# A change to a kernel

A Trainium2 kernel in raw Bass. Each change is traced through the code before it is run; then its result is given, and at the end why.

## The inputs

From the reference program:

~~~python
kernel_name = 'mk_decoder_postln_d1_seqx_r8_0cf0f8'
~~~

The reference program's inputs, by name, type and shape:

~~~text
x: float32 [4, 256, 256]
ctx_2048: float32 [4, 256, 256]
mask_Bx1xS2_ff0: float32 [4, 1, 256]
L0_attn_Wqkv: float32 [768, 256]
L0_attn_b_qkv: float32 [768]
L0_attn_Wout: float32 [256, 256]
L0_attn_b_out: float32 [256]
L0_ffn_w_fc: float32 [640, 256]
L0_ffn_w_proj: float32 [256, 640]
~~~

## The kernel

This version passes the check below. Parts that the changes do not touch are left out, as marked.

~~~python
from contextlib import ExitStack
import numpy as np
import concourse.bass as bass
from concourse import mybir
F32 = mybir.dt.float32
BF16 = mybir.dt.bfloat16
FP16 = mybir.dt.float16
I32 = mybir.dt.int32
ALU = mybir.AluOpType
ACT = mybir.ActivationFunctionType
AX = mybir.AxisListType
P = 128
B, S, D, H = 4, 256, 256, 16
HD = D // H
T = B * S
TB = T // P
DC = D // P
F = 640
FC = F // P
HALF = T // 2
HC = P // HD
PAIRS = H // 2
GROUPS = H // 4
PRODUCTS = [(0, 0), (0, 1), (1, 0), (1, 1), (0, 2), (2, 0)]
ROW_BIAS = HD * len(PRODUCTS)
ROW_MAX = ROW_BIAS + 3
ROWS = ROW_MAX + 3
TRI = P + 2 * P
MASKED = -1.0e9
LN_EPS = 1e-5
FP8_MAX = 448.0
FP8_EPS = 1e-12
EXPONENT = 0x7F800000
FP8_SMALLEST = 2.0 ** -6
H_SCALE = 0.25
BANK_SM, BANK_ST, BANK_O, BANK_Y = 0, 4, 6, 7
F1_BANKS = (6, 7, 0, 1)
P_SLOTS = 8
def decoder_kernel(nc, x_nat, x_tr, ctx_in, mask_in, w_qk, b_qk, w_v, b_v, w_out, b_out, w_fc, w_proj,
                   alibi, out):
    es = ExitStack()
    with es:
        def sb(name, shape, dt=F32):
            return es.enter_context(nc.sbuf_tensor(name, shape, dt))
        def sem(name):
            return es.enter_context(nc.semaphore(name))
        xT = sb("xT", [P, DC, T])
        x_res = sb("x_res", [P, TB, D])
# ... lines 49 to 54 left out
        wfc = sb("wfc", [P, DC, F])
        wpj = sb("wpj", [P, FC, D])
        wfc_t = sb("wfc_t", [P, DC, F], FP16)
        wpj_t = sb("wpj_t", [P, FC, D], FP16)
        w_low = sb("w_low", [P, FC * D], FP16)
        kv_ctx = sb("kv_ctx", [P, TB, D])
# ... lines 61 to 63 left out
        ident = sb("ident", [P, P], BF16)
        ident_f = sb("ident_f", [P, P])
        mask_qk = sb("mask_qk", [P, 2, P], BF16)
        mask_kq = sb("mask_kq", [P, 2, P], BF16)
# ... lines 68 to 70 left out
        stack_q = sb("stack_q", [P, B * H * S], BF16)
        stack_k = sb("stack_k", [P, B * H * S], BF16)
        v_nat = sb("v_nat", [P, TB, D])
        v_b = sb("v_b", [P, 2, H, 2 * HD])
        negm3 = sb("negm3", [P, H, 3])
        negm = sb("negm", [P, 2, H])
        negm_r = sb("negm_r", [P, 2, 2, H])
        negm_p = sb("negm_p", [P, 2, P // H, H], BF16)
        negm_T = sb("negm_T", [3 * H, S], BF16)
        pT = sb("pT", [P, P_SLOTS, TRI])
        o_raw = sb("o_raw", [P, GROUPS, S])
        rden = sb("rden", [P, 2, H])
# ... lines 83 to 91 left out
        sc = sb("sc", [P, 32])
# ... lines 93 to 111 left out
        magic = xT[:].rearrange("p c (a n) -> p (c a) n", n=D)
        xy = kv_ctx
        ps = es.enter_context(nc.psum_tensor("ps", [P, 8, 512], F32))
        ld = {n: sem("ld_" + n) for n in (
            "xT0", "xT1", "wqk", "bqk", "x", "wv", "bv", "bo", "wo", "wfc", "wpj", "ctx", "mask")}
        consts = sem("consts")
        pool_step = sem("pool_step")
        xres_done = sem("xres_done")
# ... lines 120 to 124 left out
        v_mm, v_done, vb_done = sem("v_mm"), sem("v_done"), sem("vb_done")
        smax_mm, smax_red, mparts, mT_mm, mT_done, mrows = (sem(n) for n in (
            "smax_mm", "smax_red", "mparts", "mT_mm", "mT_done", "mrows"))
        st_mm, exp_done, pv_mm, o_copied = sem("st_mm"), sem("exp_done"), sem("pv_mm"), sem("o_copied")
        ot_mm, rden_done, o_done, oT_mm, oT_done, y_mm, r1_done = (sem(n) for n in (
            "ot_mm", "rden_done", "o_done", "oT_mm", "oT_done", "y_mm", "r1_done"))
        stat_done, aggr_done = sem("stat_done"), sem("aggr_done")
# ... lines 132 to 137 left out
        kvq_done, tern_done, ctx_scaled, kv_scaled, kv_clipped, kv_magic = (sem(n) for n in (
            "kvq_done", "tern_done", "ctx_scaled", "kv_scaled", "kv_clipped", "kv_magic"))
# ... lines 140 to 145 left out
        stored = sem("stored")
        def wait(eng, s, value):
            if isinstance(value, int) and value <= 0:
                return
            eng.wait_ge(s, value)
        def cols(b, i, first, count):
            at = (b * H + i) * S + first
            return slice(at, at + count) if isinstance(b, int) else bass.ds(at, count)
        def blocks(b):
            return slice(2 * b, 2 * b + 2) if isinstance(b, int) else bass.ds(2 * b, 2)
        def block(b, i):
            return slice(2 * b + i, 2 * b + i + 1) if isinstance(b, int) else bass.ds(2 * b + i, 1)
        def diag(bank):
            return ps[:, bank, :].rearrange("p (a c) -> p a c", c=2 * P)[:, :, 0:P]
        units = [(half, j) for half in range(2) for j in range(4)]
        def unit_part(n, i):
            half, j = units[n]
            return parts[:, i, j // 2, 2 * half:2 * half + 2, (j % 2) * S:(j % 2 + 1) * S]
        def head(i):
            return HC * (i % 2) + i // 2
        blk_ctx = es.enter_context(nc.Block())
        @blk_ctx.sync
        def _(sp):
# ... lines 169 to 175 left out
            for b in range(B):
                for qk, stack in ((0, stack_q), (1, stack_k)):
                    sp.wait_ge(qk_p2, 4 * (b // 2) + 2 * qk + 2)
                    for g, pair in enumerate(PRODUCTS):
                        sp.dma_start(stack[HD * g:HD * (g + 1), cols(b, 0, 0, H * S)],
                                     parts[:, pair[qk], qk, b, :]).then_inc(stacked[b], 16)
            sp.dma_start(maskb[:], mask_in.rearrange("b a n -> (a b) n").partition_broadcast(P))\
                .then_inc(ld["mask"], 16)
            def max_rows(b):
                sp.wait_ge(mT_done, b + 1)
                sp.dma_start(stack_q[ROW_MAX:ROW_MAX + 3, cols(b, 0, 0, H * S)], negm_T[:]).then_inc(mrows, 16)
            for b in range(B):
                max_rows(b)
            out_v = out.rearrange("b (c p) n -> p (b c) n", p=P)
            for n in range(B):
                sp.wait_ge(y_done, 2 * n + 2)
                sp.dma_start(out_v[:, 2 * n:2 * n + 2, :], y_out[:, 2 * n:2 * n + 2, :]).then_inc(stored, 16)
            sp.wait_ge(stored, 16 * (TB // 2))
        @blk_ctx.gpsimd
        def _(pool):
            steps = [0]
            def step(ins):
                steps[0] += 1
                ins.then_inc(pool_step, 1)
                pool.wait_ge(pool_step, steps[0])
            nc.gpsimd.memset(ones_b[:], 1.0).then_inc(consts, 1)
            nc.gpsimd.memset(v_b[:], 1.0)
            nc.gpsimd.memset(expo[:], -0.5)
            nc.gpsimd.memset(negm_p[:], 0.0)
            nc.gpsimd.memset(ident_f[:], 0.0)
            nc.gpsimd.memset(mask_qk[:], 0.0)
            step(nc.gpsimd.memset(mask_kq[:], 0.0))
            nc.gpsimd.affine_select(out=ident_f[:], in_=ident_f[:], compare_op=ALU.not_equal, fill=1.0,
                                    base=0, pattern=[[-1, P]], channel_multiplier=1)
            nc.gpsimd.affine_select(out=mask_qk[:], in_=mask_qk[:], compare_op=ALU.is_ge, fill=MASKED,
                                    base=0, pattern=[[0, 2], [-1, P]], channel_multiplier=1)
            step(nc.gpsimd.affine_select(out=mask_kq[:], in_=mask_kq[:], compare_op=ALU.is_ge, fill=MASKED,
                                         base=0, pattern=[[0, 2], [1, P]], channel_multiplier=-1))
            nc.gpsimd.tensor_copy(ident[:], ident_f[:]).then_inc(consts, 1)
            for stack, row in ((stack_q, ROW_BIAS), (stack_k, ROW_MAX)):
                pool.dma_start(stack[row:row + 3, :].rearrange("p (a t) -> p a t", a=B * H // 4),
# ... lines 217 to 233 left out
            step(nc.gpsimd.tensor_tensor(out=sc[:, 23:24], in0=sc[:, 22:23], in1=sc[:, 15:16], op=ALU.mult))
            nc.gpsimd.tensor_scalar(sc[:, 24:25], sc[:, 23:24], H_SCALE ** -2, None, ALU.mult)\
                .then_inc(tern_done, 1)
            def ternarise(i):
                w2, wt2 = ((wfc, wfc_t), (wpj, wpj_t))[i]
                w2, wt2 = w2[:].rearrange("p a n -> p (a n)"), wt2[:].rearrange("p a n -> p (a n)")
                nc.gpsimd.tensor_scalar(w_low[:], w2, sc[:, 18 + i:19 + i], None, ALU.is_lt)
                step(nc.gpsimd.tensor_scalar(wt2, w2, sc[:, 16 + i:17 + i], None, ALU.is_gt))
                nc.gpsimd.tensor_tensor(out=wt2, in0=wt2, in1=w_low[:], op=ALU.subtract).then_inc(tern_done, 1)
            def copy_values(b):
                wait(pool, pv_mm, b * GROUPS)
                nc.gpsimd.tensor_copy(v_b[:, :, :, 0:HD],
                                      v_nat[:, blocks(b), :].rearrange("p k (h d) -> p k h d", h=H))\
                    .then_inc(vb_done, 1)
            def rstds(n):
                pool.wait_ge(aggr_done, 2 * n + 2)
                side = 0 if n < B else n % 2
                nc.gpsimd.tensor_scalar(ve[:, side, :], mv[:, side, :, 1], LN_EPS, None, ALU.add)\
                    .then_inc(ve_done, 1)
                pool.wait_ge(ve_done, n + 1)
                nc.gpsimd.tensor_tensor(out=rstd[:, side, :], in0=ve[:, side, :], in1=expo[:],
                                        op=ALU.pow).then_inc(rstd_done, 1)
            def add_mask(b):
                pool.wait_ge(x1_done, 2 * b + 2)
                nc.gpsimd.tensor_tensor(out=x1m[:, 2 * b:2 * b + 2, :], in0=x1[:, 2 * b:2 * b + 2, :],
                                        in1=maskb[:, b, :].unsqueeze(1).to_broadcast([P, 2, D]),
                                        op=ALU.add).then_inc(x1m_done, 1)
            pool.wait_ge(v_done, 4)
            copy_values(0)
            for n in range(B):
                pool.wait_ge(kv_scaled, n + 1)
                k2 = kv_ctx[:, 2 * n:2 * n + 2, :]
                nc.gpsimd.tensor_scalar(k2, k2, FP8_MAX, -FP8_MAX, ALU.min, ALU.max).then_inc(kv_clipped, 1)
            def round_context(n):
                pool.wait_ge(kv_magic, n + 1)
                k2, m2 = kv_ctx[:, 2 * n:2 * n + 2, :], magic[:, 2 * n:2 * n + 2, :]
                step(nc.gpsimd.tensor_tensor(out=k2, in0=k2, in1=m2, op=ALU.add))
                nc.gpsimd.tensor_tensor(out=kv_q[:, 2 * n:2 * n + 2, :], in0=k2, in1=m2, op=ALU.subtract)\
                    .then_inc(kvq_done, 1)
            ternarise(0)
            copy_values(1)
            round_context(0)
            round_context(1)
            pool.wait_ge(ld["mask"], 16)
            rstds(0)
            add_mask(0)
            copy_values(2)
            round_context(2)
            round_context(3)
            rstds(1)
            add_mask(1)
            copy_values(3)
            ternarise(1)
            rstds(2)
            add_mask(2)
            rstds(3)
            pool.wait_ge(x_max, 1)
            nc.gpsimd.partition_all_reduce(sc[:, 11:12], sc[:, 10:11], P, bass.bass_isa.ReduceOp.max)\
                .then_inc(x_all, 1)
            add_mask(3)
            for n in range(B, 3 * B):
                rstds(n)
        @blk_ctx.scalar
        def _(act):
            act.dma_start(bqk[:], b_qk).then_inc(ld["bqk"], 16)
            act.dma_start(wv[:], w_v.rearrange("(c p) n -> p c n", p=P)).then_inc(ld["wv"], 16)
            act.dma_start(bv[:], b_v.partition_broadcast(P)).then_inc(ld["bv"], 16)
# ... lines 301 to 313 left out
            def sum_weights(w, col):
                nc.scalar.activation(pT[:].rearrange("p a n -> p (a n)")[:, 0:FC * D],
                                     w[:].rearrange("p a n -> p (a n)"), ACT.Abs,
                                     accum_out=sc[:, col:col + 1]).then_inc(wsum, 1)
# ... lines 318 to 330 left out
            def exps(b, p):
                for i in (2 * p, 2 * p + 1):
                    act.wait_ge(st_mm, b * H + i + 1)
                    if i % 4 == 0:
                        wait(act, pv_mm, b * GROUPS + i // 4 - 1)
                    nc.scalar.activation(pT[:, i % P_SLOTS, :], ps[:, BANK_ST + i % 2, 0:TRI], ACT.Exp)\
                        .then_inc(exp_done, 1)
            def copy_o(b, i):
                act.wait_ge(pv_mm, b * GROUPS + 2 * i + 2)
                wait(act, ot_mm, b * 2)
                nc.scalar.activation(o_raw[:, 2 * i:2 * i + 2, :].rearrange("p g q -> p (g q)"),
                                     ps[:, BANK_O, :], ACT.Copy).then_inc(o_copied, 1)
            def copy_oT(b):
                act.wait_ge(oT_mm, b + 1)
                wait(act, y_mm, b)
                nc.scalar.activation(oT[:].rearrange("p c q -> p (c q)"), ps[:, BANK_Y, :], ACT.Copy)\
                    .then_inc(oT_done, 1)
            def copy_max(b):
                act.wait_ge(mT_mm, b + 1)
                wait(act, mrows, b * 16)
                nc.scalar.activation(negm_T[:], ps[0:3 * H, BANK_Y, 0:P].bitcast(BF16), ACT.Copy)\
                    .then_inc(mT_done, 1)
            def body(b, prev, nxt):
                for p in range(PAIRS):
                    exps(b, p)
                    if p == 0 and prev:
                        copy_o(b - 1, 1)
                    if p == 4 and prev:
                        copy_oT(b - 1)
                    if p == 5:
                        copy_o(b, 0)
                    if p == 6 and nxt:
                        copy_max(b + 1)
            copy_max(0)
            body(0, False, True)
            with act.Fori(1, B - 1) as b:
                body(b, True, True)
# ... lines 368 to 374 left out
            def x2_high(n):
                act.wait_ge(x2T_mm, n + 1)
                nc.scalar.activation(x2_hi[:, :, n * S:(n + 1) * S],
                                     ps[:, 4 + n % 2, :].rearrange("p (c t) -> p c t", c=DC), ACT.Copy)\
                    .then_inc(x2hi_done, 1)
# ... lines 380 to 396 left out
        def _(dve):
            v = nc.vector
            steps = [0]
            def step(ins):
                steps[0] += 1
                ins.then_inc(dve_step, 1)
                dve.wait_ge(dve_step, steps[0])
            dve.wait_ge(ld["bqk"], 16)
            v.tensor_scalar(bqk[:, 0:2], bqk[:, 0:2], HD ** -0.5, None, ALU.mult).then_inc(bq_done, 1)
            def qk_parts(n):
                t3, r3 = (a[:, n % 2, :].rearrange("p (b t) -> p b t", b=2) for a in (qk_t, qk_r))
                dve.wait_ge(qk_p0, n + 1)
                v.tensor_tensor(out=r3, in0=t3, in1=unit_part(n, 0), op=ALU.subtract).then_inc(qk_r1, 1)
                dve.wait_ge(qk_r1, n + 1)
                v.tensor_copy(unit_part(n, 1), r3).then_inc(qk_p1, 1)
                dve.wait_ge(qk_p1, n + 1)
                v.tensor_tensor(out=unit_part(n, 2), in0=r3, in1=unit_part(n, 1), op=ALU.subtract)\
                    .then_inc(qk_p2, 1)
# ... lines 415 to 422 left out
            def fp8_scale(amax, scale, inverse):
                step(v.tensor_scalar(sc[:, 20:21], amax, FP8_EPS, None, ALU.max))
                step(v.reciprocal(sc[:, 21:22], sc[:, 20:21]))
                v.tensor_scalar(inverse, sc[:, 20:21], 1.0 / FP8_MAX, None, ALU.mult)
                return v.tensor_scalar(scale, sc[:, 21:22], FP8_MAX, None, ALU.mult)
            def rounding(dst, y):
                step(v.tensor_scalar(dst.bitcast(I32), y.bitcast(I32), EXPONENT, None, ALU.bitwise_and))
                return v.tensor_scalar(dst, dst, FP8_SMALLEST, 1.5 * 2.0 ** 20, ALU.max, ALU.mult)
# ... lines 431 to 437 left out
            dve.wait_ge(ctx_all, 1)
            fp8_scale(sc[:, 1:2], sc[:, 8:9], sc[:, 9:10]).then_inc(ctx_scaled, 1)
            def row_max(b, p):
                dve.wait_ge(smax_mm, b * PAIRS + p + 1)
                if p == 0:
                    wait(dve, mparts, b * 7)
                bank = BANK_SM + 2 * (p % 2)
                v.tensor_reduce(negm3[:, 2 * p:2 * p + 2, :],
                                ps[:, bank:bank + 2, 0:TRI].rearrange("p e (a k) -> p e a k", k=P), AX.X, ALU.max,
                                negate=True).then_inc(smax_red, 1)
            def max_parts(b):
                dve.wait_ge(smax_red, (b + 1) * PAIRS)
                wait(dve, mT_mm, b)
                if isinstance(b, int) and b == 0:
                    dve.wait_ge(consts, 2)
                v.tensor_copy(negm[:, 0, :], negm3[:, :, 0]).then_inc(mparts, 1)
                v.tensor_tensor(out=negm[:, 1, :], in0=negm3[:, :, 1], in1=negm3[:, :, 2], op=ALU.min)\
                    .then_inc(mparts, 1)
                dve.wait_ge(mparts, b * 7 + 2)
                v.tensor_copy(negm_p[:, :, 0, :], negm[:]).then_inc(mparts, 1)
                dve.wait_ge(mparts, b * 7 + 3)
                v.tensor_tensor(out=negm_r[:, 0, :, :], in0=negm[:], in1=negm_p[:, :, 0, :], op=ALU.subtract)\
                    .then_inc(mparts, 1)
                dve.wait_ge(mparts, b * 7 + 4)
                v.tensor_copy(negm_p[:, :, 1, :], negm_r[:, 0, :, :]).then_inc(mparts, 1)
                dve.wait_ge(mparts, b * 7 + 5)
                v.tensor_tensor(out=negm_r[:, 1, :, :], in0=negm_r[:, 0, :, :], in1=negm_p[:, :, 1, :],
                                op=ALU.subtract).then_inc(mparts, 1)
                dve.wait_ge(mparts, b * 7 + 6)
                v.tensor_copy(negm_p[:, :, 2, :], negm_r[:, 1, :, :]).then_inc(mparts, 1)
            def normalise(b, i):
                dve.wait_ge(ot_mm, 2 * b + i + 1)
                wait(dve, oT_mm, b)
                heads = ps[:, BANK_Y, :].rearrange("p (h d) -> p h d", d=2 * HD)
                v.reciprocal(rden[:, i, :].unsqueeze(2), heads[:, :, HD:HD + 1]).then_inc(rden_done, 1)
                dve.wait_ge(rden_done, 2 * b + i + 1)
                for c in range(DC):
                    last = v.tensor_tensor(out=o_nrm[:, i, c * P:(c + 1) * P].rearrange("p (h d) -> p h d", d=HD),
                                           in0=heads[:, c:H:DC, 0:HD],
                                           in1=rden[:, i, c:H:DC].unsqueeze(2).to_broadcast([P, HC, HD]),
                                           op=ALU.mult)
                last.then_inc(o_done, 1)
            def add_residual(b):
                dve.wait_ge(y_mm, b + 1)
                if isinstance(b, int) and b == 0:
                    dve.wait_ge(xres_done, 1)
                v.tensor_tensor(out=r1[:, blocks(b), :], in0=ps[:, BANK_Y, :].rearrange("p (k n) -> p k n", k=2),
                                in1=x_res[:, blocks(b), :], op=ALU.add).then_inc(r1_done, 1)
                statistics(lambda i: r1[:, block(b, i), :], b, 0, r1_done, b + 1)
            def statistics(rows, n, parity, summed, count):
                dve.wait_ge(summed, 1)
                dve.wait_ge(summed, count)
                wait(dve, aggr_done, 2 * n)
                for i in range(2):
                    v.bn_stats(stats[:, i, :], rows(i)).then_inc(stat_done, 1)
                for i in range(2):
                    dve.wait_ge(stat_done, 1)
                    dve.wait_ge(stat_done, 2 * n + i + 1)
                    v.bn_aggr(mv[:, parity, i, :], stats[:, i, :]).then_inc(aggr_done, 1)
            def first_norm(b):
                dve.wait_ge(rstd_done, b + 1)
                for i in range(2):
                    v.tensor_scalar(x1[:, block(b, i), :], r1[:, block(b, i), :], mv[:, 0, i, 0:1],
                                    rstd[:, 0, i:i + 1], ALU.subtract, ALU.mult).then_inc(x1_done, 1)
                dve.wait_ge(x1_done, 2 * b + 2)
                v.tensor_reduce(amax[:, b:b + 1] if isinstance(b, int) else amax[:, bass.ds(b, 1)],
                                x1[:, blocks(b), :], AX.XY, ALU.max, apply_absolute_value=True).then_inc(b_max, 1)
            def body(b, prev, nxt):
                for p in range(PAIRS):
                    if nxt:
                        row_max(b + 1, p)
                    if prev and p in (2, 4):
                        normalise(b - 1, p // 2 - 1)
                if nxt:
                    max_parts(b + 1)
                if prev:
                    add_residual(b - 1)
                    first_norm(b - 1)
            for p in range(PAIRS):
                row_max(0, p)
                if p % 2 == 0:
                    qk_parts(4 + p // 2)
            max_parts(0)
            for n in range(B):
                dve.wait_ge(kv_clipped, n + 1)
                rounding(magic[:, 2 * n:2 * n + 2, :], kv_ctx[:, 2 * n:2 * n + 2, :]).then_inc(kv_magic, 1)
            body(0, False, True)
            with dve.Fori(1, B - 1) as b:
                body(b, True, True)
            body(B - 1, True, False)
            normalise(B - 1, 0)
# ... lines 529 to 537 left out
            def unit(a, n):
                return a[:, 2 * n:2 * n + 2, :].rearrange("p a n -> p (a n)")
# ... lines 540 to 546 left out
            def turned(n):
                dve.wait_ge(xqT_mm, n + 1)
                v.tensor_scalar(x_qT[:, :, n * S:(n + 1) * S],
                                ps[:, n % 2, 0:S].bitcast(BF16).rearrange("p (c t) -> p c t", c=DC),
                                -FP8_MAX, None, ALU.max).then_inc(xqT_done, 1)
# ... lines 552 to 563 left out
            def x2_low(n):
                dve.wait_ge(x2hi_done, n + 1)
                v.tensor_tensor(out=x2_lo[:, :, n * S:(n + 1) * S],
                                in0=ps[:, 4 + n % 2, :].rearrange("p (c t) -> p c t", c=DC),
                                in1=x2_hi[:, :, n * S:(n + 1) * S], op=ALU.subtract).then_inc(x2lo_done, 1)
# ... lines 569 to 579 left out
            def last_residual(n):
                dve.wait_ge(f2_mm, n + 1)
                v.scalar_tensor_tensor(unit(r1, n), ps[:, 2 + n, :], sc[:, 24:25], unit(x2, n),
                                       ALU.mult, ALU.add).then_inc(r3_done, 1)
                statistics(lambda i: r1[:, 2 * n + i, :], 2 * B + n, (2 * B + n) % 2, r3_done, n + 1)
# ... lines 585 to 607 left out
        def _(pe):
            mm = nc.tensor.matmul
            pe.wait_ge(ld["wqk"], 16)
            def project_qk(n):
                half, j = units[n]
                if j == 0:
                    pe.wait_ge(ld[f"xT{half}"], 16)
                wait(pe, qk_f32, n - 3)
                for c in range(DC):
                    last = mm(ps[:, 4 + n % 4, :], wqk[:, c, j, :], xT[:, c, half * HALF:(half + 1) * HALF],
                              start=(c == 0), stop=(c == DC - 1))
                last.then_inc(qk_mm, 1)
# ... lines 620 to 630 left out
            def score_max(b, p):
                wait(pe, smax_red, b * PAIRS + p - 1)
                for e in range(2):
                    i, bank = 2 * p + e, BANK_SM + 2 * (p % 2) + e
                    mm(diag(bank), ident[:], mask_qk[:], start=True, stop=False, skip_group_check=True)
                    mm(ps[:, bank, 0:P], stack_q[0:ROW_MAX, cols(b, i, 0, P)], stack_k[0:ROW_MAX, cols(b, i, 0, P)],
                       start=False, stop=False, skip_group_check=True)
                    last = mm(ps[:, bank, P:TRI], stack_q[0:ROW_MAX, cols(b, i, P, P)],
                              stack_k[0:ROW_MAX, cols(b, i, 0, S)], start=False, stop=True, skip_group_check=True)
                last.then_inc(smax_mm, 1)
            def scores(b, p):
                if p == 0:
                    pe.wait_ge(mrows, (b + 1) * 16)
                for i in (2 * p, 2 * p + 1):
                    wait(pe, exp_done, b * H + i - 1)
                    bank = BANK_ST + i % 2
                    mm(diag(bank), ident[:], mask_kq[:], start=True, stop=False, skip_group_check=True)
                    mm(ps[:, bank, 0:S], stack_k[0:ROWS, cols(b, i, 0, P)], stack_q[0:ROWS, cols(b, i, 0, S)],
                       start=False, stop=False, skip_group_check=True)
                    mm(ps[:, bank, S:TRI], stack_k[0:ROWS, cols(b, i, P, P)], stack_q[0:ROWS, cols(b, i, P, P)],
                       start=False, stop=True, skip_group_check=True).then_inc(st_mm, 1)
            def max_to_rows(b):
                pe.wait_ge(mparts, (b + 1) * 7)
                wait(pe, r1_done, b - 1)
                for i in range(2):
                    last = nc.tensor.transpose(ps[:, BANK_Y, i * P // 2:(i + 1) * P // 2].bitcast(BF16),
                                               negm_p[:, i, :, :].rearrange("p a h -> p (a h)"), ident[:])
                last.then_inc(mT_mm, 1)
            def values(b, g):
                pe.wait_ge(exp_done, b * H + 4 * g + 4)
                if g == 0:
                    pe.wait_ge(vb_done, b + 1)
                if g % 2 == 0:
                    wait(pe, o_copied, 2 * b + g // 2)
                o = (g % 2) * S
                for k in range(2):
                    for j in range(4):
                        prob = pT[:, (4 * g + j) % P_SLOTS, :]
                        last = mm(ps[32 * j:32 * j + 32, BANK_O, o + k * P:o + S], v_b[:, k, head(4 * g + j), :],
                                  prob[:, 0:S] if k == 0 else prob[:, S:TRI], start=(k == 0), stop=(k == 1),
                                  skip_group_check=True)
                last.then_inc(pv_mm, 1)
            def queries_down(b, i):
                if i == 0:
                    pe.wait_ge(o_copied, 2 * b + 2)
                    if isinstance(b, int) and b == B - 1:
                        pe.wait_ge(r1_done, b)
                    else:
                        pe.wait_ge(mT_done, b + 2)
                else:
                    pe.wait_ge(o_done, 2 * b + 1)
                for g in range(GROUPS):
                    last = nc.tensor.transpose(ps[:, BANK_Y, g * P:(g + 1) * P],
                                               o_raw[:, g, i * P:(i + 1) * P], ident_f[:])
                last.then_inc(ot_mm, 1)
            def features_down(b):
                pe.wait_ge(o_done, 2 * b + 2)
                for i in range(2):
                    for c in range(DC):
                        last = nc.tensor.transpose(ps[:, BANK_Y, c * S + i * P:c * S + (i + 1) * P],
                                                   o_nrm[:, i, c * P:(c + 1) * P], ident_f[:])
                last.then_inc(oT_mm, 1)
            def project(b):
                pe.wait_ge(oT_done, b + 1)
                for i in range(2):
                    for c in range(DC):
                        last = mm(ps[:, BANK_Y, i * D:(i + 1) * D], oT[:, c, i * P:(i + 1) * P], wo[:, c, :],
                                  start=(c == 0), stop=(c == DC - 1))
                last.then_inc(y_mm, 1)
            def body(b, prev, nxt):
                for p in range(PAIRS):
                    scores(b, p)
                    if p == 0 and prev:
                        values(b - 1, 3)
                    if p == 3:
                        values(b, 0)
                    if p == 4 and prev:
                        project(b - 1)
                    if p == 5:
                        values(b, 1)
                    if p == 5 and nxt:
                        max_to_rows(b + 1)
                    if p == 7:
                        values(b, 2)
                    for q in (2 * p, 2 * p + 1):
                        if nxt and q < PAIRS:
                            score_max(b + 1, q)
                        if prev and q in (2, 4):
                            queries_down(b - 1, q // 2 - 1)
                        if prev and q == 6:
                            features_down(b - 1)
            pe.wait_ge(consts, 2)
            pe.wait_ge(stacked[0], 12 * 16)
            pe.wait_ge(stack_const, 3 * 16)
            pe.wait_ge(v_done, 4)
            for p in range(PAIRS):
                score_max(0, p)
                if p % 2 == 0:
                    project_qk(4 + p // 2)
            pe.wait_ge(qk_f32, 8)
            max_to_rows(0)
            pe.wait_ge(stacked[1], 12 * 16)
            pe.wait_ge(ld["wo"], 16)
            body(0, False, True)
# ... lines 735 to 809 left out
def kernel(x, ctx_2048, mask_Bx1xS2_ff0, L0_attn_Wqkv, L0_attn_b_qkv, L0_attn_Wout, L0_attn_b_out,
# ... lines 811 to 815 left out
    x, ctx, mask, wqkv, bqkv, wout, bout, wfc, wproj = (_np.asarray(a) for a in (
        x, ctx_2048, mask_Bx1xS2_ff0, L0_attn_Wqkv, L0_attn_b_qkv, L0_attn_Wout, L0_attn_b_out,
        L0_ffn_w_fc, L0_ffn_w_proj))
# ... lines 819 to 824 left out
    for part in range(3):
# ... lines 826 to 834 left out
    args = [nc.dram_tensor(n, a.shape, _mybir.dt.from_np(a.dtype), kind="ExternalInput").ap()
            for n, a in arrays.items()]
    y = nc.dram_tensor("y", (B, S, D), F32, kind="ExternalOutput").ap()
# ... lines 838 to 841 left out
~~~

## The check

Each version is built for the chip and then run in the instruction-level simulator with its race detector on. The run must end, and the outputs must be finite and agree with the reference within bounds. A version can fail by a data race, a semaphore race, a deadlock, NaN or inf, wrong values, a read of memory that it has not written, or a refusal by the build. The simulator fills memory that was never written with NaN and refuses most reads of bytes that still belong to an earlier tile.

## Change 1, to the kernel above

~~~diff
--- before.py
+++ after.py
@@ -71,12 +71,11 @@
         stack_q = sb("stack_q", [P, B * H * S], BF16)
         stack_k = sb("stack_k", [P, B * H * S], BF16)
         v_nat = sb("v_nat", [P, TB, D])
-        v_b = sb("v_b", [P, 2, H, 2 * HD])
+        v_ones = sb("v_ones", [P, 2, H, 2 * HD])
         negm3 = sb("negm3", [P, H, 3])
-        negm = sb("negm", [P, 2, H])
-        negm_r = sb("negm_r", [P, 2, 2, H])
-        negm_p = sb("negm_p", [P, 2, P // H, H], BF16)
-        negm_T = sb("negm_T", [3 * H, S], BF16)
+        negm_r = sb("negm_r", [P, 2, 2, HC])
+        negm_p = sb("negm_p", [P, 2, 2, P // HC, HC], BF16)
+        negm_T = sb("negm_T", [3 * HC, 2, S], BF16)
         pT = sb("pT", [P, P_SLOTS, TRI])
         o_raw = sb("o_raw", [P, GROUPS, S])
         rden = sb("rden", [P, 2, H])
@@ -125,7 +124,8 @@
         v_mm, v_done, vb_done = sem("v_mm"), sem("v_done"), sem("vb_done")
         smax_mm, smax_red, mparts, mT_mm, mT_done, mrows = (sem(n) for n in (
             "smax_mm", "smax_red", "mparts", "mT_mm", "mT_done", "mrows"))
-        st_mm, exp_done, pv_mm, o_copied = sem("st_mm"), sem("exp_done"), sem("pv_mm"), sem("o_copied")
+        st_mm, exp_done, pv_mm, o_copied = (sem(n) for n in (
+            "st_mm", "exp_done", "pv_mm", "o_copied"))
         ot_mm, rden_done, o_done, oT_mm, oT_done, y_mm, r1_done = (sem(n) for n in (
             "ot_mm", "rden_done", "o_done", "oT_mm", "oT_done", "y_mm", "r1_done"))
         stat_done, aggr_done = sem("stat_done"), sem("aggr_done")
@@ -148,6 +148,13 @@
             if isinstance(value, int) and value <= 0:
                 return
             eng.wait_ge(s, value)
+        def wait_apart(eng, s, value):
+            if isinstance(value, int):
+                eng.wait_ge(s, value)
+            else:
+                value = eng.snap(eng.to_reg(value))
+                eng.wait_ge(s, 1)
+                eng.wait_ge(s, value)
         def cols(b, i, first, count):
             at = (b * H + i) * S + first
             return slice(at, at + count) if isinstance(b, int) else bass.ds(at, count)
@@ -181,11 +188,6 @@
                                      parts[:, pair[qk], qk, b, :]).then_inc(stacked[b], 16)
             sp.dma_start(maskb[:], mask_in.rearrange("b a n -> (a b) n").partition_broadcast(P))\
                 .then_inc(ld["mask"], 16)
-            def max_rows(b):
-                sp.wait_ge(mT_done, b + 1)
-                sp.dma_start(stack_q[ROW_MAX:ROW_MAX + 3, cols(b, 0, 0, H * S)], negm_T[:]).then_inc(mrows, 16)
-            for b in range(B):
-                max_rows(b)
             out_v = out.rearrange("b (c p) n -> p (b c) n", p=P)
             for n in range(B):
                 sp.wait_ge(y_done, 2 * n + 2)
@@ -199,18 +201,18 @@
                 ins.then_inc(pool_step, 1)
                 pool.wait_ge(pool_step, steps[0])
             nc.gpsimd.memset(ones_b[:], 1.0).then_inc(consts, 1)
-            nc.gpsimd.memset(v_b[:], 1.0)
+            nc.gpsimd.memset(v_ones[:], 1.0).then_inc(consts, 1)
             nc.gpsimd.memset(expo[:], -0.5)
             nc.gpsimd.memset(negm_p[:], 0.0)
-            nc.gpsimd.memset(ident_f[:], 0.0)
             nc.gpsimd.memset(mask_qk[:], 0.0)
-            step(nc.gpsimd.memset(mask_kq[:], 0.0))
-            nc.gpsimd.affine_select(out=ident_f[:], in_=ident_f[:], compare_op=ALU.not_equal, fill=1.0,
-                                    base=0, pattern=[[-1, P]], channel_multiplier=1)
+            nc.gpsimd.memset(mask_kq[:], 0.0)
+            step(nc.gpsimd.memset(ident_f[:], 0.0))
             nc.gpsimd.affine_select(out=mask_qk[:], in_=mask_qk[:], compare_op=ALU.is_ge, fill=MASKED,
                                     base=0, pattern=[[0, 2], [-1, P]], channel_multiplier=1)
-            step(nc.gpsimd.affine_select(out=mask_kq[:], in_=mask_kq[:], compare_op=ALU.is_ge, fill=MASKED,
-                                         base=0, pattern=[[0, 2], [1, P]], channel_multiplier=-1))
+            nc.gpsimd.affine_select(out=mask_kq[:], in_=mask_kq[:], compare_op=ALU.is_ge, fill=MASKED,
+                                    base=0, pattern=[[0, 2], [1, P]], channel_multiplier=-1)
+            step(nc.gpsimd.affine_select(out=ident_f[:], in_=ident_f[:], compare_op=ALU.not_equal, fill=1.0,
+                                         base=0, pattern=[[-1, P]], channel_multiplier=1))
             nc.gpsimd.tensor_copy(ident[:], ident_f[:]).then_inc(consts, 1)
             for stack, row in ((stack_q, ROW_BIAS), (stack_k, ROW_MAX)):
                 pool.dma_start(stack[row:row + 3, :].rearrange("p (a t) -> p a t", a=B * H // 4),
@@ -234,20 +236,9 @@
             step(nc.gpsimd.tensor_tensor(out=sc[:, 23:24], in0=sc[:, 22:23], in1=sc[:, 15:16], op=ALU.mult))
             nc.gpsimd.tensor_scalar(sc[:, 24:25], sc[:, 23:24], H_SCALE ** -2, None, ALU.mult)\
                 .then_inc(tern_done, 1)
-            def ternarise(i):
-                w2, wt2 = ((wfc, wfc_t), (wpj, wpj_t))[i]
-                w2, wt2 = w2[:].rearrange("p a n -> p (a n)"), wt2[:].rearrange("p a n -> p (a n)")
-                nc.gpsimd.tensor_scalar(w_low[:], w2, sc[:, 18 + i:19 + i], None, ALU.is_lt)
-                step(nc.gpsimd.tensor_scalar(wt2, w2, sc[:, 16 + i:17 + i], None, ALU.is_gt))
-                nc.gpsimd.tensor_tensor(out=wt2, in0=wt2, in1=w_low[:], op=ALU.subtract).then_inc(tern_done, 1)
-            def copy_values(b):
-                wait(pool, pv_mm, b * GROUPS)
-                nc.gpsimd.tensor_copy(v_b[:, :, :, 0:HD],
-                                      v_nat[:, blocks(b), :].rearrange("p k (h d) -> p k h d", h=H))\
-                    .then_inc(vb_done, 1)
             def rstds(n):
-                pool.wait_ge(aggr_done, 2 * n + 2)
-                side = 0 if n < B else n % 2
+                wait_apart(pool, aggr_done, 2 * n + 2)
+                side = n % 2 if isinstance(n, int) and n >= B else 0
                 nc.gpsimd.tensor_scalar(ve[:, side, :], mv[:, side, :, 1], LN_EPS, None, ALU.add)\
                     .then_inc(ve_done, 1)
                 pool.wait_ge(ve_done, n + 1)
@@ -258,8 +249,6 @@
                 nc.gpsimd.tensor_tensor(out=x1m[:, 2 * b:2 * b + 2, :], in0=x1[:, 2 * b:2 * b + 2, :],
                                         in1=maskb[:, b, :].unsqueeze(1).to_broadcast([P, 2, D]),
                                         op=ALU.add).then_inc(x1m_done, 1)
-            pool.wait_ge(v_done, 4)
-            copy_values(0)
             for n in range(B):
                 pool.wait_ge(kv_scaled, n + 1)
                 k2 = kv_ctx[:, 2 * n:2 * n + 2, :]
@@ -270,27 +259,24 @@
                 step(nc.gpsimd.tensor_tensor(out=k2, in0=k2, in1=m2, op=ALU.add))
                 nc.gpsimd.tensor_tensor(out=kv_q[:, 2 * n:2 * n + 2, :], in0=k2, in1=m2, op=ALU.subtract)\
                     .then_inc(kvq_done, 1)
-            ternarise(0)
-            copy_values(1)
-            round_context(0)
-            round_context(1)
+            def body(b, prev, nxt):
+                for p in range(PAIRS):
+                    if not nxt and p % 2 == 1:
+                        round_context(p // 2)
+                if prev:
+                    rstds(b - 1)
+            body(0, False, True)
+            with pool.Fori(1, B - 1) as b:
+                body(b, True, True)
+            body(B - 1, True, False)
             pool.wait_ge(ld["mask"], 16)
-            rstds(0)
-            add_mask(0)
-            copy_values(2)
-            round_context(2)
-            round_context(3)
-            rstds(1)
-            add_mask(1)
-            copy_values(3)
-            ternarise(1)
-            rstds(2)
-            add_mask(2)
-            rstds(3)
+            for n in range(B - 1):
+                add_mask(n)
+            rstds(B - 1)
             pool.wait_ge(x_max, 1)
             nc.gpsimd.partition_all_reduce(sc[:, 11:12], sc[:, 10:11], P, bass.bass_isa.ReduceOp.max)\
                 .then_inc(x_all, 1)
-            add_mask(3)
+            add_mask(B - 1)
             for n in range(B, 3 * B):
                 rstds(n)
         @blk_ctx.scalar
@@ -345,23 +331,44 @@
                 wait(act, y_mm, b)
                 nc.scalar.activation(oT[:].rearrange("p c q -> p (c q)"), ps[:, BANK_Y, :], ACT.Copy)\
                     .then_inc(oT_done, 1)
-            def copy_max(b):
-                act.wait_ge(mT_mm, b + 1)
-                wait(act, mrows, b * 16)
-                nc.scalar.activation(negm_T[:], ps[0:3 * H, BANK_Y, 0:P].bitcast(BF16), ACT.Copy)\
+            def copy_max(b, half):
+                act.wait_ge(mT_mm, 2 * b + half + 1)
+                wait(act, mrows, 16 * (2 * b + half - 1))
+                nc.scalar.activation(negm_T[:, half, :], ps[0:3 * HC, BANK_Y, 0:P].bitcast(BF16), ACT.Copy)\
                     .then_inc(mT_done, 1)
+            def send_max(b, half):
+                act.wait_ge(mT_done, 2 * b + half + 1)
+                act.dma_start(stack_q[ROW_MAX:ROW_MAX + 3, cols(b, HC * half, 0, HC * S)], negm_T[:, half, :])\
+                    .then_inc(mrows, 16)
+            def copy_values(b):
+                wait(act, pv_mm, b * GROUPS)
+                nc.scalar.activation(v_ones[:, :, :, 0:HD],
+                                     v_nat[:, blocks(b), :].rearrange("p k (h d) -> p k h d", h=H), ACT.Copy)\
+                    .then_inc(vb_done, 1)
             def body(b, prev, nxt):
                 for p in range(PAIRS):
                     exps(b, p)
-                    if p == 0 and prev:
-                        copy_o(b - 1, 1)
-                    if p == 4 and prev:
-                        copy_oT(b - 1)
-                    if p == 5:
+                    if p == 2:
+                        copy_values(b)
+                    if p == 0:
+                        copy_max(b, 1)
+                        if prev:
+                            copy_o(b - 1, 1)
+                    if p == 1:
+                        send_max(b, 1)
+                    if p == 4:
                         copy_o(b, 0)
-                    if p == 6 and nxt:
-                        copy_max(b + 1)
-            copy_max(0)
+                    if p == 5 and nxt:
+                        copy_max(b + 1, 0)
+                    if p == 6:
+                        if nxt:
+                            send_max(b + 1, 0)
+                        if prev:
+                            copy_oT(b - 1)
+            copy_max(0, 0)
+            send_max(0, 0)
+            act.wait_ge(v_done, 4)
+            act.wait_ge(consts, 2)
             body(0, False, True)
             with act.Fori(1, B - 1) as b:
                 body(b, True, True)
@@ -439,36 +446,38 @@
             fp8_scale(sc[:, 1:2], sc[:, 8:9], sc[:, 9:10]).then_inc(ctx_scaled, 1)
             def row_max(b, p):
                 dve.wait_ge(smax_mm, b * PAIRS + p + 1)
-                if p == 0:
-                    wait(dve, mparts, b * 7)
+                if p % 4 == 0:
+                    wait(dve, mparts, 6 * (2 * b + p // 4))
                 bank = BANK_SM + 2 * (p % 2)
                 v.tensor_reduce(negm3[:, 2 * p:2 * p + 2, :],
                                 ps[:, bank:bank + 2, 0:TRI].rearrange("p e (a k) -> p e a k", k=P), AX.X, ALU.max,
                                 negate=True).then_inc(smax_red, 1)
-            def max_parts(b):
-                dve.wait_ge(smax_red, (b + 1) * PAIRS)
-                wait(dve, mT_mm, b)
-                if isinstance(b, int) and b == 0:
-                    dve.wait_ge(consts, 2)
-                v.tensor_copy(negm[:, 0, :], negm3[:, :, 0]).then_inc(mparts, 1)
-                v.tensor_tensor(out=negm[:, 1, :], in0=negm3[:, :, 1], in1=negm3[:, :, 2], op=ALU.min)\
+            def max_parts(b, half):
+                done = 6 * (2 * b + half)
+                dve.wait_ge(smax_red, b * PAIRS + 4 * half + 4)
+                wait(dve, mT_mm, 2 * b + half - 1)
+                if isinstance(b, int) and b == 0 and half == 0:
+                    dve.wait_ge(consts, 3)
+                three = negm3[:, HC * half:HC * (half + 1), :]
+                negm, (r0, r1_), (p0, p1, p2) = (three[:, :, 0:2].rearrange("p h k -> p k h"),
+                                                 (negm_r[:, 0], negm_r[:, 1]),
+                                                 (negm_p[:, half, :, part, :] for part in range(3)))
+                v.tensor_tensor(out=three[:, :, 1], in0=three[:, :, 1], in1=three[:, :, 2], op=ALU.min)\
                     .then_inc(mparts, 1)
-                dve.wait_ge(mparts, b * 7 + 2)
-                v.tensor_copy(negm_p[:, :, 0, :], negm[:]).then_inc(mparts, 1)
-                dve.wait_ge(mparts, b * 7 + 3)
-                v.tensor_tensor(out=negm_r[:, 0, :, :], in0=negm[:], in1=negm_p[:, :, 0, :], op=ALU.subtract)\
-                    .then_inc(mparts, 1)
-                dve.wait_ge(mparts, b * 7 + 4)
-                v.tensor_copy(negm_p[:, :, 1, :], negm_r[:, 0, :, :]).then_inc(mparts, 1)
-                dve.wait_ge(mparts, b * 7 + 5)
-                v.tensor_tensor(out=negm_r[:, 1, :, :], in0=negm_r[:, 0, :, :], in1=negm_p[:, :, 1, :],
-                                op=ALU.subtract).then_inc(mparts, 1)
-                dve.wait_ge(mparts, b * 7 + 6)
-                v.tensor_copy(negm_p[:, :, 2, :], negm_r[:, 1, :, :]).then_inc(mparts, 1)
-            def normalise(b, i):
+                dve.wait_ge(mparts, done + 1)
+                v.tensor_copy(p0, negm).then_inc(mparts, 1)
+                dve.wait_ge(mparts, done + 2)
+                v.tensor_tensor(out=r0, in0=negm, in1=p0, op=ALU.subtract).then_inc(mparts, 1)
+                dve.wait_ge(mparts, done + 3)
+                v.tensor_copy(p1, r0).then_inc(mparts, 1)
+                dve.wait_ge(mparts, done + 4)
+                v.tensor_tensor(out=r1_, in0=r0, in1=p1, op=ALU.subtract).then_inc(mparts, 1)
+                dve.wait_ge(mparts, done + 5)
+                v.tensor_copy(p2, r1_).then_inc(mparts, 1)
+            def normalise(b, i, bank=BANK_Y):
                 dve.wait_ge(ot_mm, 2 * b + i + 1)
                 wait(dve, oT_mm, b)
-                heads = ps[:, BANK_Y, :].rearrange("p (h d) -> p h d", d=2 * HD)
+                heads = ps[:, bank, :].rearrange("p (h d) -> p h d", d=2 * HD)
                 v.reciprocal(rden[:, i, :].unsqueeze(2), heads[:, :, HD:HD + 1]).then_inc(rden_done, 1)
                 dve.wait_ge(rden_done, 2 * b + i + 1)
                 for c in range(DC):
@@ -485,14 +494,12 @@
                                 in1=x_res[:, blocks(b), :], op=ALU.add).then_inc(r1_done, 1)
                 statistics(lambda i: r1[:, block(b, i), :], b, 0, r1_done, b + 1)
             def statistics(rows, n, parity, summed, count):
-                dve.wait_ge(summed, 1)
-                dve.wait_ge(summed, count)
+                wait_apart(dve, summed, count)
                 wait(dve, aggr_done, 2 * n)
                 for i in range(2):
                     v.bn_stats(stats[:, i, :], rows(i)).then_inc(stat_done, 1)
                 for i in range(2):
-                    dve.wait_ge(stat_done, 1)
-                    dve.wait_ge(stat_done, 2 * n + i + 1)
+                    wait_apart(dve, stat_done, 2 * n + i + 1)
                     v.bn_aggr(mv[:, parity, i, :], stats[:, i, :]).then_inc(aggr_done, 1)
             def first_norm(b):
                 dve.wait_ge(rstd_done, b + 1)
@@ -502,25 +509,45 @@
                 dve.wait_ge(x1_done, 2 * b + 2)
                 v.tensor_reduce(amax[:, b:b + 1] if isinstance(b, int) else amax[:, bass.ds(b, 1)],
                                 x1[:, blocks(b), :], AX.XY, ALU.max, apply_absolute_value=True).then_inc(b_max, 1)
+            def ternarise(i):
+                w2, wt2 = ((wfc, wfc_t), (wpj, wpj_t))[i]
+                w2, wt2 = w2[:].rearrange("p a n -> p (a n)"), wt2[:].rearrange("p a n -> p (a n)")
+                step(v.tensor_scalar(w_low[:], w2, sc[:, 18 + i:19 + i], None, ALU.is_lt))
+                v.scalar_tensor_tensor(wt2, w2, sc[:, 16 + i:17 + i], w_low[:], ALU.is_gt, ALU.subtract)\
+                    .then_inc(tern_done, 1)
+            def context_magic():
+                for n in range(B):
+                    dve.wait_ge(kv_clipped, n + 1)
+                    rounding(magic[:, 2 * n:2 * n + 2, :], kv_ctx[:, 2 * n:2 * n + 2, :]).then_inc(kv_magic, 1)
             def body(b, prev, nxt):
                 for p in range(PAIRS):
                     if nxt:
                         row_max(b + 1, p)
-                    if prev and p in (2, 4):
-                        normalise(b - 1, p // 2 - 1)
-                if nxt:
-                    max_parts(b + 1)
+                        if p == 3:
+                            max_parts(b + 1, 0)
+                    elif p == 0:
+                        context_magic()
+                    elif p == 3:
+                        dve.wait_ge(tern_done, 1)
+                    elif p == 4:
+                        ternarise(0)
+                    elif p == 6:
+                        ternarise(1)
+                    if prev and p in (2, 3):
+                        normalise(b - 1, p - 2)
                 if prev:
                     add_residual(b - 1)
+                if nxt:
+                    max_parts(b + 1, 1)
+                if prev:
                     first_norm(b - 1)
             for p in range(PAIRS):
                 row_max(0, p)
+                if p == 3:
+                    max_parts(0, 0)
                 if p % 2 == 0:
                     qk_parts(4 + p // 2)
-            max_parts(0)
-            for n in range(B):
-                dve.wait_ge(kv_clipped, n + 1)
-                rounding(magic[:, 2 * n:2 * n + 2, :], kv_ctx[:, 2 * n:2 * n + 2, :]).then_inc(kv_magic, 1)
+            max_parts(0, 1)
             body(0, False, True)
             with dve.Fori(1, B - 1) as b:
                 body(b, True, True)
@@ -639,8 +666,8 @@
                               stack_k[0:ROW_MAX, cols(b, i, 0, S)], start=False, stop=True, skip_group_check=True)
                 last.then_inc(smax_mm, 1)
             def scores(b, p):
-                if p == 0:
-                    pe.wait_ge(mrows, (b + 1) * 16)
+                if p % 4 == 0:
+                    pe.wait_ge(mrows, 16 * (2 * b + p // 4 + 1))
                 for i in (2 * p, 2 * p + 1):
                     wait(pe, exp_done, b * H + i - 1)
                     bank = BANK_ST + i % 2
@@ -649,12 +676,17 @@
                        start=False, stop=False, skip_group_check=True)
                     mm(ps[:, bank, S:TRI], stack_k[0:ROWS, cols(b, i, P, P)], stack_q[0:ROWS, cols(b, i, P, P)],
                        start=False, stop=True, skip_group_check=True).then_inc(st_mm, 1)
-            def max_to_rows(b):
-                pe.wait_ge(mparts, (b + 1) * 7)
-                wait(pe, r1_done, b - 1)
+            def max_to_rows(b, half):
+                pe.wait_ge(mparts, 6 * (2 * b + half + 1))
+                if half == 0 and not (isinstance(b, int) and b <= 1):
+                    pe.wait_ge(o_done, 2 * b - 2)
+                elif half == 0 and b == 1:
+                    pe.wait_ge(mT_done, 2)
+                elif isinstance(b, int) and b == 0 and half == 1:
+                    pe.wait_ge(mT_done, 1)
                 for i in range(2):
                     last = nc.tensor.transpose(ps[:, BANK_Y, i * P // 2:(i + 1) * P // 2].bitcast(BF16),
-                                               negm_p[:, i, :, :].rearrange("p a h -> p (a h)"), ident[:])
+                                               negm_p[:, half, i, :, :].rearrange("p a h -> p (a h)"), ident[:])
                 last.then_inc(mT_mm, 1)
             def values(b, g):
                 pe.wait_ge(exp_done, b * H + 4 * g + 4)
@@ -666,7 +698,8 @@
                 for k in range(2):
                     for j in range(4):
                         prob = pT[:, (4 * g + j) % P_SLOTS, :]
-                        last = mm(ps[32 * j:32 * j + 32, BANK_O, o + k * P:o + S], v_b[:, k, head(4 * g + j), :],
+                        last = mm(ps[32 * j:32 * j + 32, BANK_O, o + k * P:o + S],
+                                  v_ones[:, k, head(4 * g + j), :],
                                   prob[:, 0:S] if k == 0 else prob[:, S:TRI], start=(k == 0), stop=(k == 1),
                                   skip_group_check=True)
                 last.then_inc(pv_mm, 1)
@@ -676,7 +709,7 @@
                     if isinstance(b, int) and b == B - 1:
                         pe.wait_ge(r1_done, b)
                     else:
-                        pe.wait_ge(mT_done, b + 2)
+                        pe.wait_ge(mT_done, 2 * b + 4)
                 else:
                     pe.wait_ge(o_done, 2 * b + 1)
                 for g in range(GROUPS):
@@ -685,6 +718,8 @@
                 last.then_inc(ot_mm, 1)
             def features_down(b):
                 pe.wait_ge(o_done, 2 * b + 2)
+                if not (isinstance(b, int) and b >= B - 2):
+                    pe.wait_ge(mT_done, 2 * b + 5)
                 for i in range(2):
                     for c in range(DC):
                         last = nc.tensor.transpose(ps[:, BANK_Y, c * S + i * P:c * S + (i + 1) * P],
@@ -700,26 +735,23 @@
             def body(b, prev, nxt):
                 for p in range(PAIRS):
                     scores(b, p)
+                    if p == 0:
+                        max_to_rows(b, 1)
                     if p == 0 and prev:
                         values(b - 1, 3)
-                    if p == 3:
-                        values(b, 0)
-                    if p == 4 and prev:
+                    if p in (2, 4, 6):
+                        values(b, p // 2 - 1)
+                    if p == 6 and prev:
+                        features_down(b - 1)
+                    if p == 7 and prev:
                         project(b - 1)
-                    if p == 5:
-                        values(b, 1)
-                    if p == 5 and nxt:
-                        max_to_rows(b + 1)
-                    if p == 7:
-                        values(b, 2)
-                    for q in (2 * p, 2 * p + 1):
-                        if nxt and q < PAIRS:
-                            score_max(b + 1, q)
-                        if prev and q in (2, 4):
-                            queries_down(b - 1, q // 2 - 1)
-                        if prev and q == 6:
-                            features_down(b - 1)
-            pe.wait_ge(consts, 2)
+                    if nxt:
+                        score_max(b + 1, p)
+                    if p in (1, 2) and prev:
+                        queries_down(b - 1, p - 1)
+                    if p == 4 and nxt:
+                        max_to_rows(b + 1, 0)
+            pe.wait_ge(consts, 3)
             pe.wait_ge(stacked[0], 12 * 16)
             pe.wait_ge(stack_const, 3 * 16)
             pe.wait_ge(v_done, 4)
@@ -728,7 +760,7 @@
                 if p % 2 == 0:
                     project_qk(4 + p // 2)
             pe.wait_ge(qk_f32, 8)
-            max_to_rows(0)
+            max_to_rows(0, 0)
             pe.wait_ge(stacked[1], 12 * 16)
             pe.wait_ge(ld["wo"], 16)
             body(0, False, True)
~~~

### Trace

1. The diff, hunk by hunk.
   - Buffers: `v_b` becomes `v_ones`, `negm` goes, and `negm_r`, `negm_p`, `negm_T` are cut into halves of HC = 8 heads.
   - `wait_apart` is added. SP loses `max_rows`.
   - Pool: memsets reordered; a third `consts` increment; `ternarise` and `copy_values` leave; a `Fori` with `rstds` appears.
   - ACT: `copy_max(b, half)`, `send_max` and `copy_values`; other copies move.
   - DVE: `max_parts(b, half)` has 6 `mparts` steps; `ternarise` and `context_magic` go in the last body; normalisation moves.
   - PE: `max_to_rows(b, half)` and new waits around BANK_Y; `values`, `features_down`, `project` move.

2. Shapes. `negm_p[:, half, i]` is [128, 16, 8], flattened to 128 columns. Part k and head h land on transposed row 8k+h, so 24 rows carry data. `ps[0:3 * HC, BANK_Y, 0:P].bitcast(BF16)` is 24 x 256, matching `negm_T[:, half, :]`. The DMA target is 3 x 2048 = 6144 elements, equal to 24*256, starting at head 8*half. The head order agrees with `negm3[:, 8*half:8*half+8]`. In `max_parts`, `negm` is [P, 2, 8], as are r0 and p0. Net growth is +768 bytes per partition (+512 negm_p, +512 negm_T, -128 negm, -128 negm_r); the total cannot be formed.

3. Are the new `consts` thresholds right? Pool increments for ones_b, v_ones, then ident. ACT waits 2 before its first v_ones write, so the memset is complete. PE and DVE wait 3, which follows the final step and the ident copy. The Trainium skill's PSUM page gives GpSimd a strict FIFO queue, but its GPSIMD page warns that cores do not synchronise; these memset, affine and copy chains stay within one core's partitions, and the semaphore counts all cores. The negm_p zeros precede the ident copy. Other `consts` waits may lie in left-out lines.

4. `mparts` arithmetic. For (b, half), done = 6(2b+half); the chain waits done+1 to done+5 and ends at done+6. PE waits 6(2b+half+1): 6 for (0,0), 12 for (0,1), 48 for (3,1). The in-place minimum follows `smax_red >= 8b+4*half+4`. Reuse of `negm_p[:, half]` needs transpose (b-1, half), the (2b+half-1)th; `wait(dve, mT_mm, 2 * b + half - 1)` is that. The shared `negm_r` is rewritten only after a wait past the previous chain. `row_max` waits 12b or 12b+6, covering both halves of negm3.

5. Could BANK_Y be overwritten early? In body(1) the PE order is max_to_rows(1,1), queries_down(0,0) and (0,1), max_to_rows(2,0), features_down(0), project(0).
   - max_to_rows(1,1) follows scores(1,0), whose `mrows` wait is 48; the third DMA follows copy_max(1,0).
   - queries_down(0,0) waits `mT_done` 4, which is copy_max(1,1).
   - queries_down(0,1) waits `o_done` 1, after normalise(0,0).
   - max_to_rows(2,0) waits `o_done` 2, both normalises.
   - features_down(0) waits `mT_done` 5, which is copy_max(2,0).
   - project(0) waits `oT_done` 1.
   - In body(2), max_to_rows(2,1) waits `mparts` 36. DVE reaches that only after add_residual(0), whose statistics waited on `r1_done`; so the bank's read is finished.

6. The ends of the same chain. In body(0), (0,1) waits `mT_done` 1 and (1,0) waits 2. The first transpose follows `qk_f32` 8, which frees bank 7 from the projections. In body(3), queries_down(2,0) waits 8 = copy_max(3,1); features_down(2) skips its wait, and no transpose for batch 4 exists. queries_down(3,0) waits `r1_done` 3, after add_residual(2).

7. Can two increments meet one `mrows` wait? scores(b,0) waits 16(2b+1). The next DMA, (b,1), is issued only after max_to_rows(b,1), which PE issues after that wait. scores(b,4) waits 16(2b+2), and the following DMA depends on max_to_rows(b+1,0), later in PE p=4. So only one DMA is in flight and the full increment separates them, as the Trainium skill's DMA page requires. negm_T reuse: copy_max(b, half) waits 16(2b+half-1), the completion of (b-1, half). send_max itself waits on `mT_done` before the DMA reads. Its targets, rows 99 to 101, are disjoint from score_max's rows 0 to 98 and from the heads scored meanwhile.

8. Probabilities and values. exps at i=8 waits `pv_mm` 4b+1, from values(b,0) at p=2; i=12 waits 4b+2, from values(b,1) at p=4. values(b,2) waits `o_copied` 2b+1, from copy_o at ACT p=4, which needs pv_mm 4b+2 already issued. ACT copy_values at p=2 waits `pv_mm` 4b, so v_ones is no longer being read, and values(b,0) waits `vb_done` b+1. v_nat is covered by `v_done` 4.

9. Does a cycle arise in a middle trip? PE p=2 issues score_max(2) before queries_down(.,1); DVE does row_max 2, then normalise 0, which releases it. PE p=4 needs max_parts(.,0) and normalise(.,1), both at DVE p=3, whose inputs precede. ACT p=5 needs that p=4 transpose; PE p=6 needs ACT p=5; ACT p=6 copies oT; PE p=7 projects. scores(b,4) needs send_max(b,1) at ACT p=1. add_residual comes after row_max 7, whose score_max follows project at PE p=7; no edge points backwards.

10. Moved DVE and Pool work. context_magic in body(3) waits `kv_clipped`; Pool clips before its bodies and rounds after `kv_magic`. `ternarise` waits `tern_done` 1 before reading Pool's thresholds, and `step` orders w_low before its read. is_gt then subtract gives (w>hi)-(w<lo), as before. Three `tern_done` increments remain, Pool's first. All step counters stay outside loops. The lines writing sc 16 to 19 are left out.

11. Loop `rstds`: n=0 and 1 in the Fori, 2 in the last body, 3 afterwards. DVE's first_norm waits rstd_done before the next statistics write mv side 0. For a register value `wait_apart` waits 1 and then the value, the pair the old code used in statistics. Every add_mask follows its `x1_done`, and the Pool waits `x_max` only after rstds(3).

12. Weighing. No fault emerges from the printed lines. The riskiest access is max_to_rows(b,1) writing BANK_Y with no direct wait on its readers; `pe.wait_ge(mparts, 6 * (2 * b + half + 1))` closes it through DVE order and scores' `mrows` wait through ACT. Residual risk lies in the left-out lines and the register-addressed DMA in ACT's loop. The forecast is a pass.

Verdict before the run: it passes the check (chance of passing: 78 in 100).

### Result

The version failed with a data race.

~~~text
RaceCondition: Single-core race (core 0)
READ(x_res) without proper synchronization with prior op WRITE(x_res) which is Pool instruction #23, but this READ is only synchronized with Pool instructions through #21.
Prior Instruction I-152 :  PL TensorTensor wait:S[ld_bo]>=16 out=[dt.float32@x_res_set:[[2048, 128], [1, 2048]]] in=[dt.float32@x_res_set:[[2048, 128], [1, 2048]], dt.float32@bo_set:[[256, 128], [0, 8], [1, 256]]] op=AluOpType.add  update:S[xres_done]++1
Current Instruction I-895 : DVE TensorTensor out=[dt.float32@x_res_set:R[DVE_tmp_900][[2048, 128], [1, 512]]] in=[dt.float32@ps_set+3584:[[4096, 128], [1, 512]], dt.float32@x_res_set:R[DVE_tmp_900][[2048, 128], [1, 512]]] op=AluOpType.add  update:S[r1_done]++1
~~~

## Trying a fix

The message pairs Pool's add into `x_res` (#23, which increments `xres_done`) with the DVE add in `add_residual`, ordered only after Pool #21. The wait on `xres_done` is guarded by `isinstance(b, int) and b == 0`. `body(0, False, True)` calls no `add_residual`; batch 0 arrives from `Fori` as a register `b - 1`, so the guard is false. The old version had the same hole, but DVE waited `kv_clipped` before `body(0, False, True)`, and those Pool clips likely follow #23, an instruction in a left-out line. Pool's `vb_done` gave a second path through PE. The change moves the rounding into `context_magic`, in the last body, and `copy_values` to ACT, so both covers go. DVE must wait `xres_done` itself. Doing so in `add_residual` covers every trip without stalling earlier DVE work. The guard in `max_parts` is sound: it is called with integer 0.

~~~diff
--- before.py
+++ after.py
@@ -489,6 +489,5 @@
             def add_residual(b):
                 dve.wait_ge(y_mm, b + 1)
-                if isinstance(b, int) and b == 0:
-                    dve.wait_ge(xres_done, 1)
+                dve.wait_ge(xres_done, 1)
                 v.tensor_tensor(out=r1[:, blocks(b), :], in0=ps[:, BANK_Y, :].rearrange("p (k n) -> p k n", k=2),
                                 in1=x_res[:, blocks(b), :], op=ALU.add).then_inc(r1_done, 1)
~~~

The wait now stands before every read of `x_res`, register-addressed or not, and the message shows a single increment of `xres_done`, so count 1 stays true in later trips. Pool's printed work from the clips on comes later, which makes a deadlock unlikely. The main risk is another access, hidden by this race, that also leaned on the removed `kv_clipped` or `vb_done` paths, perhaps in left-out lines. A pass is more likely than not. Chance of passing: 77 in 100.

The patched version failed with a data race.

~~~text
RaceCondition: Single-core race (core 0)
WRITE(w_low) without proper synchronization with prior op READ(w_low) which is DVE instruction #158, but this WRITE is only synchronized with DVE instructions through #157.
Prior Instruction I-995 : DVE TensorScalarPtr wait:S[dve_step]>=7 out=[dt.float16@wfc_t_set:[[1280, 128], [1, 1280]]] in=[dt.float32@wfc_set:[[1280, 128], [1, 1280]], dt.float32@sc_set+16:[[32, 128], [1, 1]], dt.float16@w_low_set:[[1280, 128], [1, 1280]]] op0=AluOpType.is_gt reverse0=False op1=AluOpType.subtract reverse1=False apply_transpose=False is_tensor_scalar_addr=False is_scalar_tensor_tensor=True is_tensor_tensor_scan=False negate_second_output=False  update:S[tern_done]++1
[cut]
~~~

### A second try, on top of the first

The `x_res` race no longer shows; the first cause held, and the run now reaches a race it hid. The message, cut after its first instruction, names I-995, DVE #158: the `scalar_tensor_tensor` of `ternarise(0)`, which reads `w_low`, writes `wfc_t` and increments `tern_done`. The write synchronized only through #157 is then the `is_lt` in `ternarise(1)`, over the same `w_low`. `step` waits for each `is_lt`, not for the closing read, and nothing in the last body between `ternarise(0)` and `ternarise(1)` waits for it either. The change set this off by moving `ternarise` to DVE with one buffer. `tern_done` gets 1 from Pool and 2 from `ternarise(0)`, so DVE must wait for 2 before `ternarise(1)`. The call site at `p == 6` is the only place where the buffer is reused.

~~~diff
--- before.py
+++ after.py
@@ -532,4 +532,5 @@
                         ternarise(0)
                     elif p == 6:
+                        dve.wait_ge(tern_done, 2)
                         ternarise(1)
                     if prev and p in (2, 3):
~~~

Only Pool's increment and that of `ternarise(0)` can precede the wait, so 2 proves the read of `w_low` complete. The third increment comes after the wait, which also keeps any consumer waiting for 2 free of a semaphore race. Both counted increments are issued earlier without needing `ternarise(1)`, so no cycle forms. What remains is a further fault behind this one, in the moved work or the left-out tail; a pass is likely. Chance of passing: 80 in 100.

The patched version passed the check.

The run confirms both waits; the patched version was not run on a chip. They cure both races, each waiting for the instruction whose effect is needed. The unmoved `xres_done` wait repeats a count already met after the first trip; once before DVE's `Fori` would do. That the clips follow #23 can be settled from the page: the only left-out Pool lines stand above the clips, and no printed Pool line writes `x_res`. The first try's "before every read of `x_res`" goes too far: Pool's own add in the message reads it too, and left-out lines may hold further reads. The second message is cut before its current instruction, so naming the `is_lt` of `ternarise(1)` was an inference, which the passing patch bears out. That `p == 6` is the only reuse of `w_low` is shown only for the printed lines.

## Why change 1 failed

The deciding rule is in the Trainium skill's overview: engines run in parallel and synchronise only through semaphores. The guard was already dead in the passing kernel, where waits meant for other buffers ordered the Pool add: `kv_clipped` directly, and `vb_done` through `values`, the copies, `project` and `y_mm`. `rstd_done` comes only after the first read. On a chip, a late Pool add would leave DVE reading `x_res` before or during the update. That is real harm, though not run.

The second fault rests on another rule: a place in the queue of VectorE, ScalarE or GpSimd is not a completion, so for the race detector a buffer's rewrite by a later compute instruction of that engine needs a wait or an explicit drain that covers its last read. On Pool, the `step` waits in `round_context` stood between the two `ternarise` calls, on later instructions of the same queue. The runs do not show whether a chip would suffer from this write after a read on one engine.

The trace in hindsight. No step visited `x_res`. Step 8 followed the move of `copy_values` only for `v_ones` and `v_nat`, and step 10 opened with "context_magic in body(3) waits `kv_clipped`". Both checked the moved work at its new place and not what the old waits had ordered for other buffers.

Steps 5, 6 and 9 used `add_residual` without testing its guard. Tracing the printed calls for the value of `b`, then listing DVE's remaining routes from Pool before the first call, would have exposed it.

Step 10 also held "`step` orders w_low before its read". That is true, but it covers only write then read. Following `w_low` on into `ternarise(1)` shows the rewrite with no wait on the read.

Step 12's "No fault emerges from the printed lines" is therefore false. The recounted byte growth (768) and the `mparts`, `mrows` and `mT_done` values in steps 2 to 7 hold.

To carry over. When a change moves work and its semaphore to another engine or later in a loop, list every buffer the old wait ordered, check that any explicit wait guarded by a Python `isinstance(b, int) and b == 0` is really emitted by some call, and follow each shared scratch buffer from its last read to its next write.
